# Ordering Pool's partial-partition memsets of the query tensor against neighbouring Pool work, with separate completion semaphores for the initial zeroing

A Trainium2 kernel in raw Bass, reviewed for correctness before it was run.

## The reference

~~~python
import numpy as np
import jax
import jax.numpy as jnp
def _softmax(x, axis=-1):
    return jax.nn.softmax(x, axis=axis)
def _gelu(x):
    return jax.nn.gelu(x, approximate=True)
def _silu(x):
    return jax.nn.silu(x)
def _sigmoid(x):
    return jax.nn.sigmoid(x)
def _layernorm(x, axis=-1, eps=1e-05):
    m = jnp.mean(x, axis=axis, keepdims=True)
    v = jnp.var(x, axis=axis, keepdims=True)
    return (x - m) / jnp.sqrt(v + eps)
def _scatter_add(tgt, idx, src, axis=0):
    return tgt.at[idx].add(src)
def _segment_sum(src, seg, n):
    return jax.ops.segment_sum(src, seg, n)
kernel_name = 'mk_sandwich_d1_jaxref_r8_2447eb'
def setup_inputs(seed: int=0):
    np.random.seed(seed)
    _w = jnp.asarray
    def _L0_attn_setup():
        import jax, jax.numpy as jnp
        import numpy as np
        EMBED_DIM = 256
        N_HEADS = 16
        HEAD_DIM = EMBED_DIM // N_HEADS
        B, T = (2, 256)
        def rope(x, pos):
            half = HEAD_DIM // 2
            freqs = 10000.0 ** (-jnp.arange(half, dtype=jnp.float32) / half)
            theta = pos[:, None].astype(jnp.float32) * freqs[None, :]
            sin = jnp.sin(theta)[None, None, :, :]
            cos = jnp.cos(theta)[None, None, :, :]
            x1 = x[..., 0::2]
            x2 = x[..., 1::2]
            return jnp.concatenate([x1 * cos - x2 * sin, x1 * sin + x2 * cos], axis=-1)
        key = jax.random.key(seed)
        k1, k2, k3, k4, k5 = jax.random.split(key, 5)
        bound_qkv = 1.0 / np.sqrt(EMBED_DIM)
        return {'x': jax.random.normal(k1, (B, T, EMBED_DIM), dtype=jnp.float32), 'w_qkv': jax.random.uniform(k2, (3 * EMBED_DIM, EMBED_DIM), minval=-bound_qkv, maxval=bound_qkv), 'b_qkv': jax.random.uniform(k3, (3 * EMBED_DIM,), minval=-bound_qkv, maxval=bound_qkv), 'w_out': jax.random.uniform(k4, (EMBED_DIM, EMBED_DIM), minval=-bound_qkv, maxval=bound_qkv), 'b_out': jax.random.uniform(k5, (EMBED_DIM,), minval=-bound_qkv, maxval=bound_qkv)}
    _L0_attn_in = _L0_attn_setup()
    def _L0_ffn_setup():
        import jax, jax.numpy as jnp
        import numpy as np
        B, S, D, H = (4, 256, 256, 1024)
        def fwht(x):
            orig_shape = x.shape
            n = orig_shape[-1]
            x = x.reshape(-1, n)
            h = 1
            while h < n:
                xb = x.reshape(-1, n // (2 * h), 2, h)
                a = xb[:, :, 0, :]
                b = xb[:, :, 1, :]
                x = jnp.stack([a + b, a - b], axis=2).reshape(-1, n)
                h *= 2
            scale = jnp.asarray(1.0 / np.sqrt(n), dtype=x.dtype)
            return (x * scale).reshape(orig_shape)
        key = jax.random.key(seed)
        kx, k1, k2, k3 = jax.random.split(key, 4)
        x = jax.random.normal(kx, (B, S, D), dtype=jnp.float32)
        W1 = jax.random.normal(k1, (H, D), dtype=jnp.float32) * (1.0 / np.sqrt(D))
        W2 = jax.random.normal(k2, (D, H), dtype=jnp.float32) * (1.0 / np.sqrt(H))
        W3 = jax.random.normal(k3, (H, D), dtype=jnp.float32) * (1.0 / np.sqrt(D))
        return {'x': x, 'W1': W1, 'W2': W2, 'W3': W3}
    _L0_ffn_in = _L0_ffn_setup()
    _d = {'L0_attn_x': _L0_attn_in['x'], 'L0_attn_w_qkv': _L0_attn_in['w_qkv'], 'L0_attn_b_qkv': _L0_attn_in['b_qkv'], 'L0_attn_w_out': _L0_attn_in['w_out'], 'L0_attn_b_out': _L0_attn_in['b_out'], 'L0_ffn_W1': _L0_ffn_in['W1'], 'L0_ffn_W2': _L0_ffn_in['W2'], 'L0_ffn_W3': _L0_ffn_in['W3']}
    _x0 = _d['L0_attn_x']
    _d['L0_attn_x'] = jax.random.normal(jax.random.fold_in(jax.random.key(seed), 1), (4, 512, 256), dtype=_x0.dtype)
    del _x0
    return _d
def reference(L0_attn_x, L0_attn_w_qkv, L0_attn_b_qkv, L0_attn_w_out, L0_attn_b_out, L0_ffn_W1, L0_ffn_W2, L0_ffn_W3):
    def _L0_attn_ref(x, w_qkv, b_qkv, w_out, b_out):
        import jax, jax.numpy as jnp
        import numpy as np
        EMBED_DIM = 256
        N_HEADS = 16
        HEAD_DIM = EMBED_DIM // N_HEADS
        B, T = (2, 256)
        def rope(x, pos):
            half = HEAD_DIM // 2
            freqs = 10000.0 ** (-jnp.arange(half, dtype=jnp.float32) / half)
            theta = pos[:, None].astype(jnp.float32) * freqs[None, :]
            sin = jnp.sin(theta)[None, None, :, :]
            cos = jnp.cos(theta)[None, None, :, :]
            x1 = x[..., 0::2]
            x2 = x[..., 1::2]
            return jnp.concatenate([x1 * cos - x2 * sin, x1 * sin + x2 * cos], axis=-1)
        Bn, Tn, D = x.shape
        qkv = x @ w_qkv.T + b_qkv
        q, k, v = jnp.split(qkv, 3, axis=-1)
        def reshape(t):
            return t.reshape(Bn, Tn, N_HEADS, HEAD_DIM).transpose(0, 2, 1, 3)
        q, k, v = map(reshape, (q, k, v))
        pos = jnp.arange(Tn)
        q = rope(q, pos)
        k = rope(k, pos)
        scale = HEAD_DIM ** (-0.5)
        attn = jnp.einsum('bhqd,bhkd->bhqk', q, k) * scale
        causal = jnp.triu(jnp.ones((Tn, Tn), dtype=bool), k=1)
        attn = jnp.where(causal[None, None], -jnp.inf, attn)
        attn = jax.nn.softmax(attn, axis=-1)
        out = jnp.einsum('bhqk,bhkd->bhqd', attn, v)
        out = out.transpose(0, 2, 1, 3).reshape(Bn, Tn, D)
        return out @ w_out.T + b_out
    def _L0_ffn_ref(x, W1, W2, W3):
        import jax, jax.numpy as jnp
        import numpy as np
        B, S, D, H = (4, 256, 256, 1024)
        def fwht(x):
            orig_shape = x.shape
            n = orig_shape[-1]
            x = x.reshape(-1, n)
            h = 1
            while h < n:
                xb = x.reshape(-1, n // (2 * h), 2, h)
                a = xb[:, :, 0, :]
                b = xb[:, :, 1, :]
                x = jnp.stack([a + b, a - b], axis=2).reshape(-1, n)
                h *= 2
            scale = jnp.asarray(1.0 / np.sqrt(n), dtype=x.dtype)
            return (x * scale).reshape(orig_shape)
        up_gate = jnp.einsum('bsd,hd->bsh', x, W1)
        up_lin = jnp.einsum('bsd,hd->bsh', x, W3)
        hidden = jax.nn.silu(up_gate) * up_lin
        hidden = fwht(hidden)
        out = jnp.einsum('bsh,dh->bsd', hidden, W2)
        return out
    x = L0_attn_x
    x = x + _layernorm(_L0_attn_ref(_layernorm(x, axis=-1), L0_attn_w_qkv, L0_attn_b_qkv, L0_attn_w_out, L0_attn_b_out), axis=-1)
    x = x + _layernorm(_L0_ffn_ref(_layernorm(x, axis=-1), L0_ffn_W1, L0_ffn_W2, L0_ffn_W3), axis=-1)
    return x
_drawn_inputs = setup_inputs
def setup_inputs(seed=0):
    import zlib
    import numpy as np
    out = dict(_drawn_inputs(seed))
    spreads = {}
    factors = {}
    for name, (base, spread) in spreads.items():
        noise = np.random.default_rng([zlib.crc32(name.encode()), seed]).standard_normal(out[name].shape)
        drawn = base * np.exp(spread * noise) if base else spread * noise
        out[name] = jnp.asarray(drawn.astype(out[name].dtype))
    for name, factor in factors.items():
        out[name] = (out[name] * factor).astype(out[name].dtype)
    return out
~~~

## The kernel before

This version failed with a data race:

~~~text
RaceCondition: Serialization hazard (Pool instruction with Q7 core 0 writing SBUF partitions 32-47 then Pool instruction with Q7 core 2 writing SBUF partitions 32-47): the earlier instruction is Pool instruction #7 and engine Pool is only synchronized with Pool instructions through #6 when the current instruction issues; two Q7 cores both reading, or both writing, the same 16 SBUF partitions at the same time can corrupt data and hang the Pool engine (seen on trn2 hardware). Make the Pool engine wait for the earlier instruction's completion before it issues the current one.
Earlier instruction:
I-4038 :  PL Memset wait:S[s_pad_zeroed]>=1 out=[dt.float32@q_t_set+131072:[[4096, 16], [1, 4096]]] mode=Const constant=0  update:S[s_zeroed]++1
Current instruction:
I-4040 :  PL TensorTensor wait:S[s_var_x]>=9 out=[dt.float32@rstd_x_set:[[4, 128], [1, 4]]] in=[dt.float32@mv_x_set+1:[[8, 128], [2, 4]], dt.float32@minus_half_set:[[4, 128], [1, 4]]] op=AluOpType.pow  update:S[s_root_x]++1
~~~

Parts that the change does not touch are left out, as marked.

~~~python
from contextlib import ExitStack
import concourse.bass as bass
from concourse import mybir
F32 = mybir.dt.float32
F32R = mybir.dt.float32r
BF16 = mybir.dt.bfloat16
ALU = mybir.AluOpType
ACT = mybir.ActivationFunctionType
AX = mybir.AxisListType
BATCHES, TOKENS, DIM, HIDDEN, HEADS = 4, 512, 256, 1024, 16
HEAD = DIM // HEADS
P = 128
TILES = TOKENS // P
CH = DIM // P
HCH = HIDDEN // P
PAIRS = HEADS // 2
GROUPS = HEADS // 4
HALF = HEAD // 2
EPS = 1e-5
X_BANK = [0, 1, 2, 5]
H_BANK = [5, 3, 5, 3]
N_BANK = [5, 7, 5, 7]
Y_BANK = [6, 4]
PV_LAG = 6
SCALE = HEAD ** -0.5
W2_SCALE = HIDDEN ** -0.5
BLOCK = 4 * HEAD
MAX_AT = 2 * HEAD
Q_SLOTS = ((0, 0), (1, 0), (3, 1))
K_SLOTS = ((0, 0), (1, 1), (3, 0))
FETCHED = 16 * 2 * (len(Q_SLOTS) + len(K_SLOTS))
KEY_COL = [0, 512, 1024, 896]
P_COLS = 1280
UNITS = []
for _qt in range(TILES):
    _n = TILES // (_qt + 1)
    UNITS += [("scores", _qt, list(range(a, a + _n))) for a in range(0, PAIRS, _n)]
N_SCORES = len(UNITS)
for _qt in range(TILES):
    _last = max(i for i, u in enumerate(UNITS) if u[0] == "scores" and u[1] == _qt)
    UNITS.insert(min(_last + 3, len(UNITS)), ("turn", _qt, []))
N_UNITS = len(UNITS)
SCORE_NO = [sum(u[0] == "scores" for u in UNITS[:n]) for n in range(N_UNITS)]
# ... lines 44 to 48 left out
MIX = """o0 o1 d0 d1 n0 n1 q0 l0 l1 e0 c0 o2 d2 y0 o3 s0 n2 y1 l2 d3 s1 n3 y2 v0 l3 q1 r0 y3 s2 s3 e1 c1 t0
    v1 e2 c2 q2 R0 r1 R1 w0 R2 R3 t1 q3 w1 r2 e3 c3 N0 N1 N2 t2 r3 N3 t3 H0 L0 H1 L1 H2 L2 H3 L3 u0 u1
    u2 u3""".split()
FIRST_MIX = "e0 c0 q0 e1 c1 q1 r0 q2 t0 r1 e2 c2 q3 t1 e3 c3 r2 t2 r3 t3".split()
MIX_LAST = """o0 o1 d0 d1 n0 n1 l0 l1 o2 d2 y0 s0 n2 o3 y1 l2 d3 s1 n3 y2 v0 l3 y3 s2 s3 v1 R0 R1 w0 R2 R3 w1 N0
# ... lines 54 to 81 left out
UNITS_AFTER = [(0, 0, 0), (2, 1, 0), (2, 1, 0), (2, 1, 0), (2, 1, 0), (2, 1, 0), (2, 2, 0), (2, 2, 0), (0, 0, 1)]
STEPS, EARLY_UNITS = feed_forward_steps(UNITS_AFTER)
STEPS_LAST, _ = feed_forward_steps(None)
UNIT_BANKS = unit_banks(EARLY_UNITS)
FIRST_UNIT_BANKS = [4 + 2 * (n % 2) for n in range(N_UNITS - 1)] + [4]
PROBS = 10
FIRST_TRANSFORM = [-1, -1, -1, -1, -1, 2, 4, 7]
FIRST_W2_PARTS = [8, 11]
ROOT_AFTER = 5
EARLY_SEND = (False, False)
NORMS = {"x": range(4), "y0": range(2), "y1": range(2, 4), "h0": range(2), "h1": range(2, 4),
         "z0": range(2), "z1": range(2, 4)}
LN_STEPS = {n: 2 * len(r) + 1 for n, r in NORMS.items()}
def layer_kernel(nc, x, w_qkv, b_qkv, w_out, b_out, w1, w3, w2, rope, hadamard, eye, mask, selector, out):
    ctx = ExitStack()
    with ctx:
        def sb(name, shape, dt=F32):
            return ctx.enter_context(nc.sbuf_tensor(name, shape, dt))
        def sem(name):
            return ctx.enter_context(nc.semaphore(name))
# ... lines 102 to 111 left out
        mask_row = sb("mask_row", [P, TOKENS], BF16)
        q_t = sb("q_t", [P, PAIRS, TOKENS], F32R)
        k_t = sb("k_t", [P, PAIRS, TOKENS], F32R)
        xt = sb("xt", [P, 2, CH, TOKENS], F32R)
        sel = sb("sel", [P, PAIRS])
        masked_scores = sb("masked_scores", [P, 2, 2, TOKENS], BF16)
        v_t = sb("v_t", [P, TILES, HEADS, 2 * HEAD])
        def arena(name, words):
            start = nc.sbuf_base
# ... lines 121 to 134 left out
        gate = place("gate", [P, 2, TOKENS], word=6656)
        hid_s = place("hid_s", [P, 2, 2, TOKENS], F32R, word=7680)
        raw_bias = place("raw_bias", [P, 4 * DIM], word=9216)[:, :]
        bias_h = place("bias_h", [P, 4 * DIM], F32R, word=10240)[:, :]
        raw_wqkv = place("raw_wqkv", [P, CH * 3 * DIM], word=6656)[:, :]
        raw_wo = place("raw_wo", [P, CH * DIM], word=8192)[:, :]
        had = place("had", [P, P], word=11264)[:, :]
        had_s = place("had_s", [P, 2, P], F32R, word=11264 + P)
        mask_f = place("mask_f", [P, P], word=11264 + 3 * P)[:, :]
        place = arena("turned_arena", 2 * CH * TOKENS)
        xt2 = place("xt2", [P, 2, CH, TOKENS], F32R)
        raw_w1 = place("raw_w1", [P, CH * HIDDEN])[:, :]
        o_t = sb("o_t", [P, GROUPS, TOKENS])
        xa = sb("xa", [P, TILES, DIM])
        xy = sb("xy", [P, 2, TILES, DIM])
        xr, y = xy[:, 0, :, :], xy[:, 1, :, :]
        raw_w2 = o_t[:, :, :].rearrange("p a b -> p (a b)")
        raw_w3 = xy[:, :, :, :].rearrange("p a b c -> p (a b c)")
        maxima = sb("maxima", [P, 2, 2, PAIRS])
        max_s = sb("max_s", [P, 2, 2, MAX_AT], F32R)
        recip = sb("recip", [P, 2, HEADS])
        stats = {n: sb("stats_" + n, [P, len(r), 6]) for n, r in NORMS.items()}
        mv = {n: sb("mv_" + n, [P, len(r), 2]) for n, r in NORMS.items()}
        minus_half = sb("minus_half", [P, TILES])
        spare = sb("spare", [P, 1])
        rstd = {n: sb("rstd_" + n, [P, TILES]) for n in ("x", "y", "h", "z")}
        shift = {n: sb("shift_" + n, [P, TILES]) for n in ("x", "y", "h", "z")}
        scratch = nc.dram_tensor("qk_scratch", [2, 2 * DIM, TOKENS], F32, kind="Internal").ap()
        q_words, k_words = q_t[:, :, :].bitcast(F32), k_t[:, :, :].bitcast(F32)
        ps = ctx.enter_context(nc.psum_tensor("ps", [P, 8, 512], F32))
        names = """x_in w_qkv_in eye_in selector_in bias_in const_in w2_in w_in xr_in
            scratch_in scratch_in_late qk_in qk_in_late out_sent
            split_h split_l w2_h w2_l made_sel zeroed eyes_made half_made mask_made bias_h bias_l had_made
            transformed transformed_h transformed_l ones_made
            var_x var_y0 var_y1 var_h0 var_h1 var_z0 var_z1 ln_x ln_y0 ln_y1 ln_h0 ln_h1 ln_z0 ln_z1
            root_x root_y0 root_y1 root_h0 root_h1 root_z0 root_z1
            norm_x turned_x xt_h xt_l qk_done v_done qk_copied v_copied roped_c roped_s rotated
            turned_qk qk_h qk_l cutting scored maxed max_h max_l max_turned rows_even rows_odd rows_zeroed pad_zeroed
            st_done exp_done masked pv_done o_copied
            turned_o recips normed turned_n on_h on_l y_done resid norm_h turned_h xt2_h xt2_l
            up_done silu_done hidden hid_h hid_l down_half down_done norm_z final""".split()
        S = {n: sem("s_" + n) for n in names}
        block = ctx.enter_context(nc.Block())
        def bank(n, cols=512):
            return ps[:, n, 0:cols]
        def triple(eng, o, lhs, rhs, first, last, skip=False):
            for n, (i, j) in enumerate(((0, 0), (0, 1), (1, 0))):
                ins = eng.matmul(o, lhs(i), rhs(j), start=first and n == 0, stop=last and n == 2,
                                 skip_group_check=skip)
            return ins
        @block.sync
        def _(sp):
            def load_x(b):
                xv = x[bass.ds(b * TOKENS, TOKENS), :].rearrange("(t p) d -> p t d", p=P)
                sp.dma_start(xa[:, :, :], xv).then_inc(S["x_in"], 16)
            def load_xr(b):
                xv = x[bass.ds(b * TOKENS, TOKENS), :].rearrange("(t p) d -> p t d", p=P)
                sp.dma_start(xr, xv).then_inc(S["xr_in"], 16)
            def pack_qk(b, early_send):
                def halves(half):
                    return slice(half * TOKENS // 2, (half + 1) * TOKENS // 2)
                def send(half):
                    for s, done in ((0, "qk_h"), (1, "qk_l")):
                        sp.wait_ge(S[done], b * TILES + (half + 1) * TILES // 2)
                        sp.dma_start(scratch[s, :, halves(half)].rearrange("(c p) t -> p c t", p=P),
                                     qk_s[:, s, :, halves(half)].bitcast(F32))\
                          .then_inc(S["scratch_in" if half == 0 else "scratch_in_late"], 16)
                def fetch_k(half):
                    c = halves(half)
                    sp.wait_ge(S["scratch_in" if half == 0 else "scratch_in_late"], b * 32 + 32)
                    for slot, ks in K_SLOTS:
                        kp = scratch[ks, DIM:2 * DIM, c].rearrange("(a e p) t -> e p a t", e=2, p=HEAD)
                        for e in range(2):
                            row = BLOCK * e + HEAD * slot
                            sp.dma_start(k_words[row:row + HEAD, :, c], kp[e])\
                              .then_inc(S["qk_in" if half == 0 else "qk_in_late"], 16)
                def fetch_q(half):
                    c = halves(half)
                    for slot, qs in Q_SLOTS:
                        qp = scratch[qs, 0:DIM, c].rearrange("(a e p) t -> e p a t", e=2, p=HEAD)
                        for e in range(2):
                            row = BLOCK * e + HEAD * slot
                            sp.dma_start(q_words[row:row + HEAD, :, c], qp[e])\
                              .then_inc(S["qk_in" if half == 0 else "qk_in_late"], 16)
# ... lines 219 to 234 left out
            for e in range(2):
                for half in range(2):
                    row = BLOCK * e + MAX_AT + PAIRS * half
                    sp.dma_start(sel[row:row + PAIRS, :], selector[HEADS * half:HEADS * half + PAIRS, 0:PAIRS])\
                      .then_inc(S["selector_in"], 16)
            load_x(0)
# ... lines 241 to 255 left out
            load_x(1)
            sp.wait_ge(S["split_l"], 4)
            load_xr(0)
            pack_qk(1, EARLY_SEND[1])
# ... lines 260 to 271 left out
        def _(pe):
# ... lines 273 to 301 left out
            def score_unit(b, n, banks):
                kind, qt, pairs = UNITS[n]
                before = [i for i in range(n) if banks[i] == banks[n]]
                if n == 0:
                    pe.wait_ge(S["qk_in"], (b + 1) * FETCHED)
                    if b:
                        pe.wait_ge(S["rows_zeroed"], 2 * b)
                    pe.wait_ge(S["qk_l"], b * TILES + TILES)
                if kind == "scores" and qt == TILES // 2 and pairs[0] == 0:
# ... lines 311 to 320 left out
                if kind == "turn":
                    pe.wait_ge(S["max_l"], b * TILES + qt + 1)
                    pe.transpose(ps[0:BLOCK, banks[n], 0:P].bitcast(F32R), max_s[:, qt % 2, :, :].rearrange("p e r -> p (e r)"),
                                 ident_r[:, :]).then_inc(S["max_turned"], 1)
                    return
                keys = (qt + 1) * P
                for i, a in enumerate(pairs):
                    for e in range(2):
                        rows = slice(BLOCK * e, BLOCK * e + BLOCK)
                        ins = pe.matmul(ps[:, banks[n] + e, i * keys:(i + 1) * keys], q_t[rows, a, qt * P:qt * P + P],
                                        k_t[rows, a, 0:keys], start=(i == 0), stop=(i == len(pairs) - 1),
                                        skip_group_check=True)
                ins.then_inc(S["scored"], 1)
            def score_t(b, h):
                rows = slice(BLOCK * (h % 2), BLOCK * (h % 2) + BLOCK)
                if h >= 2:
                    pe.wait_ge(S["exp_done"], b * HEADS + h - 1)
                for kt in range(TILES):
                    col = 3 * (h % 2) * 512 + KEY_COL[kt]
                    n = TOKENS - kt * P
                    ins = pe.matmul(ps[:, col // 512, col % 512:col % 512 + n], k_t[rows, h // 2, kt * P:kt * P + P],
                                    q_t[rows, h // 2, kt * P:TOKENS], start=(kt != 3), stop=(kt != 1), skip_group_check=True)
                ins.then_inc(S["st_done"], 1)
            def values(b, g, kt):
                if kt == 0:
                    if g == 0:
                        pe.wait_ge(S["norm_z"], b * TILES + TILES)
                    pe.wait_ge(S["masked"], b * HEADS + 4 * g + 4)
                    if g >= 2:
                        pe.wait_ge(S["o_copied"], b * GROUPS + g - 1)
# ... lines 351 to 357 left out
            def attend(b, ahead):
                pe.wait_ge(S["maxed"], (b + 1) * N_SCORES)
                for h in range(HEADS + PV_LAG):
                    if h < 4:
                        pe.wait_ge(S["rows_odd" if h % 2 else "rows_even"], 2 * (b + 1) * TILES - 1 + h // 2)
                    if h < HEADS:
                        score_t(b, h)
                    if h == HEADS + 1 and ahead:
                        pe.wait_ge(S["exp_done"], b * HEADS + HEADS)
                        for t in range(TILES):
                            turn_x(b + 1, t)
# ... lines 369 to 439 left out
                if t == TILES - 1:
                    ins.then_inc(S["down_done"], 1)
            def feed_forward(b, steps):
                for kind, n, i in steps:
                    if kind == "up":
                        up(b, n, i)
                    elif kind == "down":
                        down(b, n, i)
                    elif kind == "unit":
                        score_unit(b + 1, n, UNIT_BANKS)
            def transform(c):
                for i in range(HCH):
                    sign = bin(i & c).count("1") % 2
                    for s in range(2):
                        ins = pe.matmul(ps[:, c // 2, (c % 2) * DIM:(c % 2) * DIM + DIM], had_s[:, sign, :],
                                        w2_s[:, s, i, :], start=(c % 2 == 0 and i == 0 and s == 0),
                                        stop=(c % 2 == 1 and i == HCH - 1 and s == 1), skip_group_check=True)
                ins.then_inc(S["transformed"], 1)
            pe.wait_ge(S["eye_in"], 16)
            for t in range(TILES):
                turn_x(0, t)
            pe.wait_ge(S["split_l"], 1)
            pe.wait_ge(S["bias_h"], 2)
            pe.wait_ge(S["bias_l"], 1)
            mix(-1, FIRST_MIX)
            pe.wait_ge(S["had_made"], 2)
            pe.wait_ge(S["w2_l"], 1)
            pe.wait_ge(S["v_copied"], TILES)
            for c in range(HCH):
                if FIRST_TRANSFORM[c] < 0:
                    transform(c)
            pe.wait_ge(S["eyes_made"], 1)
            pe.wait_ge(S["zeroed"], 2)
            pe.wait_ge(S["pad_zeroed"], 1)
            pe.wait_ge(S["made_sel"], 4)
            for n in range(N_UNITS):
                score_unit(0, n, FIRST_UNIT_BANKS)
                for c in range(HCH):
                    if FIRST_TRANSFORM[c] == n:
                        transform(c)
            pe.wait_ge(S["ones_made"], 1)
            pe.wait_ge(S["split_l"], 4)
            pe.wait_ge(S["transformed_l"], 1)
            for b in range(BATCHES - 1):
                attend(b, True)
                mix(b, MIX)
                feed_forward(b, STEPS)
            attend(BATCHES - 1, False)
            mix(BATCHES - 1, MIX_LAST)
            feed_forward(BATCHES - 1, STEPS_LAST)
        @block.scalar
        def _(act):
            def high(b, t, turned, src, dst, done):
                act.wait_ge(S[turned], b * TILES + t + 1)
                act.activation(dst, src, ACT.Copy).then_inc(S[done], 1)
            def two(src):
                return src.rearrange("p (c n) -> p c n", n=P)
            def xt_high(b, t):
                high(b, t, "turned_x", two(ps[:, X_BANK[t], 0:DIM]), xt[:, 0, :, t * P:t * P + P], "xt_h")
            def qk_high(b, t):
                high(b, t, "turned_qk", two(ps[:, 7, :]), qk_s[:, 0, :, t * P:t * P + P], "qk_h")
            def copy_qkv(b, t):
                act.wait_ge(S["qk_done"], b * TILES + t + 1)
                if t >= 2:
                    act.wait_ge(S["roped_s"], b * TILES + t - 1)
                    act.wait_ge(S["roped_c"], b * TILES + t - 1)
                act.activation(qk_b[:, t % 2, :], bank(t % 2), ACT.Copy).then_inc(S["qk_copied"], 1)
                act.wait_ge(S["v_done"], b * TILES + t + 1)
                act.activation(v_t[:, t, :, 0:HEAD], ps[:, 2, 0:DIM].rearrange("p (h d) -> p h d", h=HEADS), ACT.Copy)\
                   .then_inc(S["v_copied"], 1)
            def exps(b, h):
                if h >= PROBS:
                    act.wait_ge(S["pv_done"], b * GROUPS + (h - PROBS) // 4 + 1)
                act.wait_ge(S["st_done"], b * HEADS + h + 1)
                src = ps[:, 3 * (h % 2):3 * (h % 2) + 3, :].rearrange("p a n -> p (a n)")[:, 0:P_COLS]
                act.activation(probs[:, h % PROBS, :], src, ACT.Exp, scale=SCALE).then_inc(S["exp_done"], 1)
# ... lines 516 to 525 left out
            def score_unit(b, n, banks):
                kind, qt, pairs = UNITS[n]
                if kind == "turn":
                    act.wait_ge(S["max_turned"], b * TILES + qt + 1)
                    for first, count in ((0, 1), (1, PAIRS - 1)):
                        for e, done in ((0, "rows_even"), (1, "rows_odd")):
                            if e == 0 or qt < TILES - 1:
                                row = BLOCK * e + MAX_AT
                                act.activation(q_t[row:row + 2 * PAIRS, first:first + count, qt * P:qt * P + P],
                                               ps[MAX_AT * e:MAX_AT * e + 2 * PAIRS, banks[n], 0:P].unsqueeze(1)
                                               .broadcast_to([2 * PAIRS, count, P]), ACT.Copy).then_inc(S[done], 1)
                elif pairs[-1] == PAIRS - 1:
                    act.wait_ge(S["maxed"], b * N_SCORES + SCORE_NO[n] + 1)
                    if qt >= 2:
                        act.wait_ge(S["max_turned"], b * TILES + qt - 1)
                    act.activation(max_s[:, qt % 2, :, 0:PAIRS], maxima[:, qt % 2, :, :], ACT.Copy).then_inc(S["max_h"], 1)
            def mix(b, order):
                for m in order:
# ... lines 544 to 566 left out
            def split(w, raw):
                act.activation(w[:, 0, :, :].rearrange("p c n -> p (c n)"), raw, ACT.Copy).then_inc(S["split_h"], 1)
            def select(n):
                rows = slice(BLOCK * (n % 2) + MAX_AT, BLOCK * (n % 2) + MAX_AT + 2 * PAIRS)
                a = slice(4 * (n // 2), 4 * (n // 2) + 4)
                act.activation(k_t[rows, a, :], sel[rows, a].unsqueeze(2).broadcast_to([2 * PAIRS, 4, TOKENS]),
                               ACT.Copy).then_inc(S["made_sel"], 1)
            act.wait_ge(S["selector_in"], 64)
            select(0)
# ... lines 576 to 578 left out
            act.wait_ge(S["bias_in"], 32)
            act.activation(bias_h, raw_bias, ACT.Copy).then_inc(S["bias_h"], 1)
            act.activation(bias_s[0:P // 2, :], raw_bias[0:P // 2, :], ACT.Copy)
            act.wait_ge(S["eye_in"], 16)
            act.activation(sixty_fourth[:, :], ident[:, :], ACT.Identity, scale=0.0, bias=2.0 / P).then_inc(S["bias_h"], 1)
            for t in range(TILES):
                xt_high(0, t)
            act.wait_ge(S["w2_in"], 16)
            act.activation(w2_s[:, 0, :, :].rearrange("p c n -> p (c n)"), raw_w2, ACT.Copy).then_inc(S["w2_h"], 1)
            mix(-1, FIRST_MIX)
            act.wait_ge(S["w_in"], 48)
# ... lines 590 to 601 left out
            def iteration(b, order, steps):
                for h in range(HEADS):
                    exps(b, h)
                if order is MIX:
# ... lines 606 to 614 left out
        def _(pool):
            def root(b, which):
                tiles = slice(NORMS[which][0], NORMS[which][-1] + 1)
                r, s = rstd[which[0]][:, tiles], shift[which[0]][:, tiles]
                pool.wait_ge(S["var_" + which], (b + 1) * LN_STEPS[which])
                pool.tensor_tensor(r, mv[which][:, :, 1], minus_half[:, tiles], ALU.pow)\
                    .then_inc(S["root_" + which], 1)
                pool.wait_ge(S["root_" + which], b + 1)
                pool.tensor_tensor(s, mv[which][:, :, 0], r, ALU.mult)\
                    .then_inc(S["ln_" + which], 1)
                if which[0] == "z":
                    pool.wait_ge(S["ln_" + which], 2 * b + 1)
                    pool.tensor_tensor(s, s, shift["y"][:, tiles], ALU.add).then_inc(S["ln_" + which], 1)
            def rope_products(b, t):
                pool.wait_ge(S["qk_copied"], b * TILES + t + 1)
                src = qk_b[:, t % 2, :].rearrange("p (h e i) -> p h e i", e=2, i=HALF)
                tab = rope_t[:, t, :, :].rearrange("p a (e i) -> p a e i", e=2)
                if t >= 1:
                    pool.wait_ge(S["rotated"], b * TILES + t)
                o = rot_s.rearrange("p (h e i) -> p h e i", e=2, i=HALF)
                for e in range(2):
                    ins = pool.tensor_tensor(o[:, :, e, :], src[:, :, 1 - e, :],
                                             tab[:, 1, e, :].unsqueeze(1).broadcast_to([P, 2 * HEADS, HALF]), ALU.mult)
                ins.then_inc(S["roped_s"], 1)
            def hid_low(b, a):
                pool.wait_ge(S["hid_h"], b * HCH + a + 1)
                pool.tensor_tensor(hid_s[:, a % 2, 1, :], gate[:, a % 2, :], hid_s[:, a % 2, 0, :].bitcast(F32),
                                   ALU.subtract).then_inc(S["hid_l"], 1)
            def max_low(b, n):
                kind, qt, pairs = UNITS[n]
                if kind == "scores" and pairs[-1] == PAIRS - 1:
                    pool.wait_ge(S["max_h"], b * TILES + qt + 1)
                    pool.tensor_tensor(max_s[:, qt % 2, :, PAIRS:2 * PAIRS], maxima[:, qt % 2, :, :],
                                       max_s[:, qt % 2, :, 0:PAIRS].bitcast(F32), ALU.subtract).then_inc(S["max_l"], 1)
            def zero_rows(b):
                pool.wait_ge(S["st_done"], (b + 1) * HEADS)
                for e in range(2):
                    row = BLOCK * e + MAX_AT
                    pool.memset(q_t[row:row + 2 * PAIRS, :, :].bitcast(F32), 0.0).then_inc(S["rows_zeroed"], 1)
            def cut(b, h):
                pool.wait_ge(S["exp_done"], b * HEADS + h + 1)
                pool.sem_inc(S["cutting"], 1)
                head = probs[:, h % PROBS, :]
                v = bass.AP(tensor=head.tensor, offset=head.offset, ap=[head.ap[0], [512, 3], [1, P]])
                pool.affine_select(out=v, in_=v, compare_op=ALU.is_ge, fill=0.0, base=0,
                                   pattern=[[0, 3], [1, P]], channel_multiplier=-1)
                v = head[:, KEY_COL[3]:KEY_COL[3] + P]
                pool.affine_select(out=v, in_=v, compare_op=ALU.is_ge, fill=0.0, base=0,
                                   pattern=[[1, P]], channel_multiplier=-1).then_inc(S["masked"], 1)
            def iteration(b, order, steps):
                for h in range(HEADS):
                    cut(b, h)
                    if h == ROOT_AFTER and order is MIX:
                        root(b + 1, "x")
                if order is MIX:
                    zero_rows(b)
                for m in order:
                    if m[0] == "e":
                        rope_products(b + 1, int(m[1]))
                    elif m[0] in "vw":
                        root(b, {"v": "y", "w": "h"}[m[0]] + m[1])
                for kind, n, i in steps:
                    if kind == "gate":
                        hid_low(b, n)
                    elif kind == "unit":
                        max_low(b + 1, n)
                    elif kind == "ln_z":
                        root(b, "z%d" % i)
            pool.memset(minus_half[:, :], -0.5).then_inc(S["half_made"], 1)
            pool.wait_ge(S["half_made"], 1)
            pool.memset(max_s[:, :, :, :].bitcast(F32), 0.0).then_inc(S["pad_zeroed"], 1)
            pool.wait_ge(S["pad_zeroed"], 1)
            pool.memset(q_t[MAX_AT:MAX_AT + 2 * PAIRS, :, :].bitcast(F32), 0.0).then_inc(S["zeroed"], 1)
            root(0, "x")
            pool.wait_ge(S["const_in"], 48)
            for m in FIRST_MIX:
                if m[0] == "e":
                    rope_products(0, int(m[1]))
            for n, (w, raw) in enumerate(((wo_s, raw_wo), (w3_s, raw_w3))):
                pool.wait_ge(S["split_h"], n + 3)
                pool.tensor_tensor(w[:, 1, :, :].rearrange("p c n -> p (c n)"), raw,
                                   w[:, 0, :, :].rearrange("p c n -> p (c n)").bitcast(F32), ALU.subtract)\
                    .then_inc(S["split_l"], 1)
            for n in range(N_UNITS):
                max_low(0, n)
            for b in range(BATCHES - 1):
                iteration(b, MIX, STEPS)
            iteration(BATCHES - 1, MIX_LAST, STEPS_LAST)
        @block.vector
        def _(dve):
            def tile_stats(which, t, src):
                dve.bn_stats(stats[which][:, t - NORMS[which][0], :], src).then_inc(S["var_" + which], 1)
            def variance(b, which):
                done, tiles, steps = S["var_" + which], len(NORMS[which]), LN_STEPS[which]
                for n in range(tiles):
                    dve.wait_ge(done, b * steps + n + 1)
                    dve.bn_aggr(mv[which][:, n, :], stats[which][:, n, :]).then_inc(done, 1)
                dve.wait_ge(done, b * steps + 2 * tiles)
                dve.tensor_scalar(mv[which][:, :, 1], mv[which][:, :, 1], EPS, None, ALU.add).then_inc(done, 1)
            def low(b, t, ready, src, h, dst, done):
                dve.wait_ge(S[ready], b * TILES + t + 1)
                dve.tensor_tensor(dst, src, h.bitcast(F32), ALU.subtract).then_inc(S[done], 1)
            def two(src):
                return src.rearrange("p (c n) -> p c n", n=P)
            def xt_low(b, t):
# ... lines 720 to 724 left out
            def rope_cos(b, t):
# ... lines 726 to 728 left out
                dve.tensor_tensor(rot[:, t % 2, :].rearrange("p (h e) -> p h e", e=HEAD),
                                  qk_b[:, t % 2, :].rearrange("p (h e) -> p h e", e=HEAD),
                                  rope_t[:, t, 0, :].unsqueeze(1).broadcast_to([P, 2 * HEADS, HEAD]), ALU.mult)\
                   .then_inc(S["roped_c"], 1)
            def rotate(b, t):
# ... lines 734 to 736 left out
            def score_unit(b, n, banks):
                kind, qt, pairs = UNITS[n]
                if kind == "turn":
                    if qt == TILES - 1:
                        dve.wait_ge(S["max_turned"], b * TILES + qt + 1)
                        row = BLOCK + MAX_AT
                        for first, count in ((0, 1), (1, PAIRS - 1)):
                            dve.tensor_copy(q_t[row:row + 2 * PAIRS, first:first + count, qt * P:qt * P + P],
                                            ps[MAX_AT:MAX_AT + 2 * PAIRS, banks[n], 0:P].unsqueeze(1)
                                            .broadcast_to([2 * PAIRS, count, P])).then_inc(S["rows_odd"], 1)
                    return
                dve.wait_ge(S["scored"], b * N_SCORES + SCORE_NO[n] + 1)
# ... lines 749 to 768 left out
            def sums(b, t):
                if t == 0:
                    dve.wait_ge(S["xr_in"], (b + 1) * 16)
                dve.wait_ge(S["turned_o"], b * TILES + t + 1)
                src = ps[:, 3 + t % 2, :].rearrange("p (h d) -> p h d", h=HEADS)
                dve.reciprocal(recip[:, t % 2, :], src[:, :, HEAD]).then_inc(S["recips"], 1)
            def quotient(b, t):
                dve.wait_ge(S["recips"], b * TILES + t + 1)
                src = ps[:, 3 + t % 2, :].rearrange("p (h d) -> p h d", h=HEADS)
                dve.tensor_tensor(y[:, t, :].rearrange("p (h d) -> p h d", h=HEADS), src[:, :, 0:HEAD],
                                  recip[:, t % 2, :].unsqueeze(2).broadcast_to([P, HEADS, HEAD]), ALU.mult)\
                   .then_inc(S["normed"], 1)
            def projected(t):
# ... lines 782 to 837 left out
                        dve.wait_ge(S["ln_z%d" % (i // 2)], 2 * b + 2)
                        dve.scalar_tensor_tensor(out=y[:, i, :], in0=ps[:, 6 + i // 2, (i % 2) * DIM:(i % 2) * DIM + DIM],
                                                 scalar=rstd["z"][:, i:i + 1], in1=xr[:, i, :],
                                                 op0=ALU.mult, op1=ALU.add).then_inc(S["norm_z"], 1)
                    elif kind == "final":
                        dve.wait_ge(S["norm_z"], b * TILES + TILES + i + 1)
                        dve.tensor_scalar(y[:, i, :], y[:, i, :], shift["z"][:, i:i + 1], None, ALU.subtract)\
                           .then_inc(S["final"], 1)
            def layer_x(b):
                dve.wait_ge(S["x_in"], (b + 1) * 16)
                for t in range(TILES):
                    tile_stats("x", t, xa[:, t, :])
                variance(b, "x")
            def iteration(b, order, steps):
                if order is MIX:
                    layer_x(b + 1)
                copy_o(b, 0)
                if order is MIX:
                    norm_x(b + 1)
                copy_o(b, 1)
                copy_o(b, 2)
                if order is MIX:
                    for t in range(TILES):
                        xt_low(b + 1, t)
                copy_o(b, 3)
                mix(b, order)
                feed_forward(b, steps)
            def split(w, raw, n):
                dve.wait_ge(S["split_h"], n)
                dve.tensor_tensor(w[:, 1, :, :].rearrange("p c n -> p (c n)"), raw,
                                  w[:, 0, :, :].rearrange("p c n -> p (c n)").bitcast(F32), ALU.subtract)\
                   .then_inc(S["split_l"], 1)
            dve.memset(q_t[BLOCK + MAX_AT:BLOCK + MAX_AT + 2 * PAIRS, :, :].bitcast(F32), 0.0).then_inc(S["zeroed"], 1)
            dve.memset(v_t[:, :, :, HEAD:2 * HEAD], 1.0).then_inc(S["ones_made"], 1)
            layer_x(0)
            split(wqkv_s, raw_wqkv, 1)
            norm_x(0)
            dve.wait_ge(S["bias_h"], 1)
            for t in range(TILES):
                xt_low(0, t)
            dve.tensor_tensor(bias_s[P // 2:P, :], raw_bias[P // 2:P, :], bias_h[P // 2:P, :].bitcast(F32), ALU.subtract)\
               .then_inc(S["bias_l"], 1)
            dve.wait_ge(S["const_in"], 48)
            dve.tensor_copy(had_s[:, 0, :], had).then_inc(S["had_made"], 1)
            dve.tensor_scalar(had_s[:, 1, :], had, -1.0, None, ALU.mult).then_inc(S["had_made"], 1)
            dve.wait_ge(S["w2_h"], 1)
            dve.tensor_tensor(w2_s[:, 1, :, :].rearrange("p c n -> p (c n)"), raw_w2,
                              w2_s[:, 0, :, :].rearrange("p c n -> p (c n)").bitcast(F32), ALU.subtract)\
               .then_inc(S["w2_l"], 1)
            mix(-1, FIRST_MIX)
            dve.tensor_copy(ident_r[:, :], ident[:, :]).then_inc(S["eyes_made"], 1)
            dve.memset(mask_row[:, 0:TOKENS - P], 0.0).then_inc(S["mask_made"], 1)
            dve.tensor_copy(mask_row[:, TOKENS - P:], mask_f).then_inc(S["mask_made"], 1)
            dve.wait_ge(S["mask_made"], 2)
            split(w1_s, raw_w1, 2)
            for n in range(N_UNITS):
                score_unit(0, n, FIRST_UNIT_BANKS)
                if n == FIRST_W2_PARTS[1]:
                    dve.wait_ge(S["transformed_h"], 1)
                    dve.scalar_tensor_tensor(out=w2_s[:, 1, :, :].rearrange("p c n -> p (c n)"),
                                             in0=ps[:, 0:4, :].rearrange("p a n -> p (a n)"), scalar=W2_SCALE,
                                             in1=w2_s[:, 0, :, :].rearrange("p c n -> p (c n)").bitcast(F32),
                                             op0=ALU.mult, op1=ALU.subtract).then_inc(S["transformed_l"], 1)
            for b in range(BATCHES - 1):
                iteration(b, MIX, STEPS)
            iteration(BATCHES - 1, MIX_LAST, STEPS_LAST)
def kernel(**inputs):
# ... lines 905 to 908 left out
    g = {k.split("L0_")[1]: np.asarray(v) for k, v in inputs.items()}
    order = np.arange(3 * DIM).reshape(3, HEADS, HALF, 2)
    order = np.concatenate([order[:2].transpose(0, 1, 3, 2).reshape(-1), order[2].reshape(-1)])
    theta = np.arange(TOKENS, dtype=np.float32)[:, None] * (
# ... lines 913 to 915 left out
    while had.shape[0] < P:
        had = np.block([[had, had], [had, -had]]).astype(np.float32)
    sel = np.zeros((2, HEADS, HEADS), np.float32)
    sel[:] = -np.eye(HEADS, dtype=np.float32)
    arrays = {
        "x": g["attn_x"].reshape(BATCHES * TOKENS, DIM),
# ... lines 922 to 931 left out
        "mask": np.triu(np.full((P, P), -1e30, np.float32), 1),
        "selector": sel.reshape(2 * HEADS, HEADS),
    }
    arrays = {f"in_{k}": np.ascontiguousarray(v) for k, v in arrays.items()}
    args = [nc.dram_tensor(k, a.shape, mybir.dt.from_np(a.dtype), kind="ExternalInput").ap() for k, a in arrays.items()]
    out = nc.dram_tensor("out_0", (BATCHES * TOKENS, DIM), F32, kind="ExternalOutput").ap()
# ... lines 938 to 941 left out
~~~

## The change

The kernel runs a transformer layer over four batches, with softmax maxima carried as extra rows of `q_t` at partitions 32–47 and 96–111. These rows are zeroed before each batch's score pass. A 16-partition Pool memset at partition 32 runs on a different Q7 core from the one that serves those partitions in 128-partition instructions, so the change makes Pool wait for completion before and after each such memset. The shared `zeroed` semaphore becomes `zeroed_even` (Pool) and `zeroed_odd` (Vector), so that Pool can wait for its own increment alone.

~~~diff
--- before.py
+++ after.py
@@ -163,9 +163,9 @@
         q_words, k_words = q_t[:, :, :].bitcast(F32), k_t[:, :, :].bitcast(F32)
         ps = ctx.enter_context(nc.psum_tensor("ps", [P, 8, 512], F32))
         names = """x_in w_qkv_in eye_in selector_in bias_in const_in w2_in w_in xr_in
             scratch_in scratch_in_late qk_in qk_in_late out_sent
-            split_h split_l w2_h w2_l made_sel zeroed eyes_made half_made mask_made bias_h bias_l had_made
+            split_h split_l w2_h w2_l made_sel zeroed_even zeroed_odd eyes_made half_made mask_made bias_h bias_l had_made
             transformed transformed_h transformed_l ones_made
             var_x var_y0 var_y1 var_h0 var_h1 var_z0 var_z1 ln_x ln_y0 ln_y1 ln_h0 ln_h1 ln_z0 ln_z1
             root_x root_y0 root_y1 root_h0 root_h1 root_z0 root_z1
             norm_x turned_x xt_h xt_l qk_done v_done qk_copied v_copied roped_c roped_s rotated
@@ -468,9 +468,10 @@
             for c in range(HCH):
                 if FIRST_TRANSFORM[c] < 0:
                     transform(c)
             pe.wait_ge(S["eyes_made"], 1)
-            pe.wait_ge(S["zeroed"], 2)
+            pe.wait_ge(S["zeroed_even"], 1)
+            pe.wait_ge(S["zeroed_odd"], 1)
             pe.wait_ge(S["pad_zeroed"], 1)
             pe.wait_ge(S["made_sel"], 4)
             for n in range(N_UNITS):
                 score_unit(0, n, FIRST_UNIT_BANKS)
@@ -647,11 +648,13 @@
                     pool.tensor_tensor(max_s[:, qt % 2, :, PAIRS:2 * PAIRS], maxima[:, qt % 2, :, :],
                                        max_s[:, qt % 2, :, 0:PAIRS].bitcast(F32), ALU.subtract).then_inc(S["max_l"], 1)
             def zero_rows(b):
                 pool.wait_ge(S["st_done"], (b + 1) * HEADS)
+                pool.wait_ge(S["masked"], (b + 1) * HEADS)
                 for e in range(2):
                     row = BLOCK * e + MAX_AT
                     pool.memset(q_t[row:row + 2 * PAIRS, :, :].bitcast(F32), 0.0).then_inc(S["rows_zeroed"], 1)
+                    pool.wait_ge(S["rows_zeroed"], 2 * b + e + 1)
             def cut(b, h):
                 pool.wait_ge(S["exp_done"], b * HEADS + h + 1)
                 pool.sem_inc(S["cutting"], 1)
                 head = probs[:, h % PROBS, :]
@@ -683,9 +686,10 @@
             pool.memset(minus_half[:, :], -0.5).then_inc(S["half_made"], 1)
             pool.wait_ge(S["half_made"], 1)
             pool.memset(max_s[:, :, :, :].bitcast(F32), 0.0).then_inc(S["pad_zeroed"], 1)
             pool.wait_ge(S["pad_zeroed"], 1)
-            pool.memset(q_t[MAX_AT:MAX_AT + 2 * PAIRS, :, :].bitcast(F32), 0.0).then_inc(S["zeroed"], 1)
+            pool.memset(q_t[MAX_AT:MAX_AT + 2 * PAIRS, :, :].bitcast(F32), 0.0).then_inc(S["zeroed_even"], 1)
+            pool.wait_ge(S["zeroed_even"], 1)
             root(0, "x")
             pool.wait_ge(S["const_in"], 48)
             for m in FIRST_MIX:
                 if m[0] == "e":
@@ -866,9 +870,9 @@
                 dve.wait_ge(S["split_h"], n)
                 dve.tensor_tensor(w[:, 1, :, :].rearrange("p c n -> p (c n)"), raw,
                                   w[:, 0, :, :].rearrange("p c n -> p (c n)").bitcast(F32), ALU.subtract)\
                    .then_inc(S["split_l"], 1)
-            dve.memset(q_t[BLOCK + MAX_AT:BLOCK + MAX_AT + 2 * PAIRS, :, :].bitcast(F32), 0.0).then_inc(S["zeroed"], 1)
+            dve.memset(q_t[BLOCK + MAX_AT:BLOCK + MAX_AT + 2 * PAIRS, :, :].bitcast(F32), 0.0).then_inc(S["zeroed_odd"], 1)
             dve.memset(v_t[:, :, :, HEAD:2 * HEAD], 1.0).then_inc(S["ones_made"], 1)
             layer_x(0)
             split(wqkv_s, raw_wqkv, 1)
             norm_x(0)
~~~

## The check

The check is the build for the chip, then a run in the instruction-level simulator with its race detector on. The run must end, and the outputs must be finite and agree with the reference within bounds. The ways it can end:

A. it passes
B. a data race: two accesses to the same memory (SBUF, PSUM or DRAM) that nothing orders, a PSUM bank conflict among them
C. a semaphore race: a wait that different increments can meet, or an increment or clear that is not ordered with a wait and can change what the wait sees
D. deadlock or hang: instructions wait on each other for ever, whether the build finds the cycle, the simulator stops, or the run times out
E. NaN or inf turns up in an output or on the way
F. wrong values: finite, but they differ from the reference by more than the check allows
G. a read of memory that was never written or still holds another tile's data, or an access out of bounds
H. the build refuses the kernel: no space, an operand or instruction that the hardware rules do not allow, or a check of the builder such as low-precision accumulation
I. the chip stops the program with an error

## The review, before the run

The reported hazard needs two Pool instructions that reach the same 16 partitions through different Q7 cores, with no completion wait between them. The first question is therefore which Pool instructions do not span 128 partitions. In the code shown there are two sites: the start-up memset of `q_t[MAX_AT:MAX_AT + 2 * PAIRS]` (rows 32–47) and the pair in `zero_rows` (rows 32–47 and 96–111). `root`, `rope_products`, `hid_low`, `max_low`, `cut` and the Pool weight splits all use 128 partitions.

**Start-up site.** The instruction in front is the `max_s` memset, and `pool.wait_ge(S["pad_zeroed"], 1)` already separates the two. Behind it, `pool.wait_ge(S["zeroed_even"], 1)` now precedes `root(0, "x")`. That is exactly the pair in the error message. Only this memset increments `zeroed_even`, so the wait cannot be met by anything else. On the old shared `zeroed`, the Vector memset could have met a wait for 1.

**`zero_rows`, front edge.** The last Pool datapath instruction is the second `affine_select` of `cut(b, 15)`, which increments `masked`. Sixteen cuts per batch give 16(b+1), and the new wait is `(b + 1) * HEADS`. It is met only when that last instruction completes. The first, unsignalled `affine_select` and `root(b + 1, "x")` at h = 5 lie earlier in the same queue.

**`zero_rows`, middle and back edge.** `rows_zeroed` takes two increments per batch. The waits are 2b+1 after the first memset and 2b+2 after the second, so they are exact for b = 0, 1, 2. The next Pool instruction is in `rope_products(b + 1, 0)`, behind the second wait. The last batch does not call `zero_rows`.

**Deadlock.** Every new Pool wait is on an increment from an instruction already issued on Pool. No new wait on another engine is added there. PE replaces one wait for 2 with two waits for 1, and both producers sit at the start of their streams.

**`q_t` across engines.**
- Pool's memset follows `st_done >= (b + 1) * HEADS`, so PE has finished reading `q_t` in `score_t`.
- PE's next scores wait for `rows_zeroed >= 2*b`. The ACT and DVE row writes follow `max_turned`, which comes later still.
- The Q DMAs use slots 0, 1 and 3, which are rows 0–31 and 48–63 of each block. They never touch the zeroed rows.

**Semaphores with two producers.**
- `rows_odd` takes six increments from ACT and two from DVE per batch, and PE waits for 8(b+1)−1. ACT's turn for qt = 2 is unit 18. Its `max_h` for qt = 3 is at unit 24, and that feeds `max_l`, then the PE turn, then DVE. ACT's six therefore always come first.
- `split_l` is raised by DVE and Pool. PE's wait for 1 precedes the QKV work that Pool's splits depend on through `qk_copied`, so only DVE can meet it.

**Other checks.**
- The semaphore list grows from 101 to 102 names, below the 256 on the core, of which some are reserved.
- The diff renames both increments and the PE wait. No other use of `zeroed` appears in the code shown.
- `root` waits between its dependent Pool steps, and `minus_half` is waited for through `half_made`.
- `max_s` is wholly zeroed before use, so the 64-column transpose reads no unwritten pad.
- Shapes, dtypes and arithmetic do not change.

**Least trust.** The Pool stream around `zero_rows` deserves the least trust, because the earlier run stopped at Pool instruction #7 and nothing later was exercised by it. The counts there close. What remains is code outside the change: the omitted lines, such as whatever supplies the first four counts that `values(0, 0, ...)` needs on `norm_z`.

Chances: A 0.80, B 0.08, C 0.02, D 0.02, E 0.01, F 0.04, G 0.01, H 0.01, I 0.01.

Forecast: A

## The result

The version failed with a data race.

~~~text
PsumBankConflict: PSUM bank conflict (core 0): PE WRITE(ps) and the earlier Activation READ(ps) both use PSUM bank 4, partitions 0-31, and nothing orders them: the earlier instruction is Activation instruction #47 and engine PE is only synchronized with Activation instructions through #46. Two engines may not access one 2048-byte PSUM bank within the same 32-partition quadrant at the same time, reads included and whether or not their bytes overlap (here partitions 0-15 on Activation and 0-127 on PE): the bank is one single-ported RAM per partition and the hardware does not arbitrate. On trn2 the NEFF runs to completion and NRT reports TRAINIUM_NC_ERROR_TYPE_PSUM_COLLISION (NRT_EXEC_COMPLETED_WITH_ERR, code 1004), a colliding read can return corrupted data and a colliding Activation or DVE write is mostly dropped; measured for every pairing of a PE write, an Activation read or write and a DVE read or write in one block, clean across quadrants and across banks. Order the two with a semaphore wait, or put them on different banks. (neuron-cc's scheduler fences such pairs, in a pass concourse does not run; Tile serializes the accesses to each PSUM bank.)
Prior Instruction I-3439 : ACT Activation out=[dt.float32r@q_t_set+131968:[[4096, 16], [512, 7], [1, 128]]] in=[dt.float32@ps_set+2048:[[4096, 16], [0, 7], [1, 128]], 0, 1, 0] func=ActivationFunctionType.Copy  update:S[s_rows_even]++1
Current Instruction I-600 :  PE Matmult out=[dt.float32@ps_set+2048:[[4096, 128], [1, 384]]] in=[dt.float32r@q_t_set+262272:[[4096, 64], [1, 384]], dt.float32r@k_t_set+262272:[[4096, 64], [1, 128]]] start_tensor_calc=True stop_tensor_calc=False tile_size=(64, 128) tile_position=(64, 0) 
~~~

## The repair

A later version passed the same check. Against the failing version:

~~~diff
--- before.py
+++ after.py
@@ -352,20 +352,23 @@
                     h = 4 * g + j
                     ins = pe.matmul(ps[32 * j:32 * j + 32, 6 + g % 2, kt * P:TOKENS], v_t[:, kt, h, :],
                                     probs[:, h % PROBS, KEY_COL[kt]:KEY_COL[kt] + TOKENS - kt * P],
                                     start=(kt == 0), stop=(kt == TILES - 1), skip_group_check=True)
                 if kt == TILES - 1:
                     ins.then_inc(S["pv_done"], 1)
             def attend(b, ahead):
                 pe.wait_ge(S["maxed"], (b + 1) * N_SCORES)
                 for h in range(HEADS + PV_LAG):
-                    if h < 4:
-                        pe.wait_ge(S["rows_odd" if h % 2 else "rows_even"], 2 * (b + 1) * TILES - 1 + h // 2)
+                    if h == 0:
+                        pe.wait_ge(S["rows_even"], 2 * (b + 1) * TILES - 1)
+                    if h == 1:
+                        pe.wait_ge(S["rows_even"], 2 * (b + 1) * TILES)
+                        pe.wait_ge(S["rows_odd"], 2 * (b + 1) * TILES)
                     if h < HEADS:
                         score_t(b, h)
                     if h == HEADS + 1 and ahead:
                         pe.wait_ge(S["exp_done"], b * HEADS + HEADS)
                         for t in range(TILES):
                             turn_x(b + 1, t)
                     if h >= PV_LAG:
                         values(b, (h - PV_LAG) // 4, (h - PV_LAG) % 4)
             def turn_o(b, t):
~~~

## Why

**The two instructions.** The ACT read writes `q_t_set+131968`. A row of `q_t` has 4096 words, so this is row 32, word 896, which is pair 1 at query tile 3 (512 + 384). With seven copies, it is the `first=1`, `e=0` trip of ACT's turn for `qt = 3`, the second and last `rows_even` increment of that turn. Its source is `ps_set+2048`, which is bank 4, partitions 0–15.

The PE matmul reads `q_t_set+262272`: row 64, pair 0, word 128. It writes 384 columns of bank 4. That is `score_t(b, 1)` at `kt = 1`: `col = 3 * (h % 2) * 512 + KEY_COL[kt]` gives 1536 + 512 = 2048. The `kt = 0` matmul before it goes to bank 3, so `kt = 1` is the first write of head 1 into bank 4.

The last unit is the turn for `qt = 3`, and `FIRST_UNIT_BANKS` ends in `[4]`. This points to batch 0. It also fits #47: by the same turn of batch 1, ACT has more than 47 activations behind it in the lines shown.

**Why nothing orders them.** `rows_even` gets two increments per turn, eight per batch. `attend` waits with

`pe.wait_ge(S["rows_odd" if h % 2 else "rows_even"], 2 * (b + 1) * TILES - 1 + h // 2)`

In batch 0 that is `rows_even >= 7` at h = 0, `rows_odd >= 7` at h = 1, `rows_even >= 8` at h = 2 and `rows_odd >= 8` at h = 3. The seventh `rows_even` is the single-pair copy for `qt = 3`, and the eighth is the seven-pair copy. When head 1 issues, PE therefore knows of ACT through #46 only, while #47 may still be reading bank 4.

For `q_t` alone the counts suffice: heads 0 and 1 read pair 0, which the seventh increments cover. They do not cover PSUM. Head 0 writes banks 0–2, but head 1 writes banks 3–5 and so takes over the bank that held the turned maxima.

**A second pair.** DVE's last `rows_odd` copy reads partitions 32–47 of the same bank. Head 1 waits for only seven of eight `rows_odd`, so that read is unordered too. The run stopped on the ACT pair and did not report this one.

**The repair.** At `h == 1` PE now waits for `2 * (b + 1) * TILES` on both semaphores. The `rows_even` wait orders #47 before the reported matmul, and the `rows_odd` wait does the same for DVE's copy. These are completion waits on the readers, so they cure the race. The `h == 0` wait keeps its old value, 7 in batch 0, which is enough there because the last turn is in bank 4 and head 0 stays in banks 0–2. The separate waits at h = 2 and 3 disappear because the h = 1 waits are at least as strong.

The change under review does not cause the failure. The lines of `attend`, the turn copies and `FIRST_UNIT_BANKS` are the same in the kernel before it, whose run stopped at the Pool race. The new run reports a PSUM conflict and no Pool race, but it too stopped early, so it does not exercise the later `zero_rows` calls. The repaired version, which keeps those waits, passed.

**Not settled.** The bank of the last turn in batches 1–3 comes from `UNIT_BANKS`, whose construction is left out. The repair's waits apply in every batch.

## On a chip

It could do harm on a chip: the Trainium skill's PSUM page reports that a TensorE write against a ScalarE read in one bank and quadrant at the same time raises `PSUM_COLLISION`, ends with status 1004 and can return wrong data. The code adds a plain overwrite hazard, since PE writes columns 0–383 over the columns 0–127 that ACT may still have to copy. Whether the two overlap in time in this kernel on a chip was not run.

## The review in hindsight

The Pool analysis held up: the next run got past the reported Pool race. The miss was forecasting A with 0.08 on B.

The step that fell short, though true as far as it goes and about `rows_odd` alone, is "PE waits for 8(b+1)−1 ... ACT's six therefore always come first." It checked which engine's increments could meet the wait and stopped there. It never asked what the missing eighth increment stands for, there or on `rows_even`. On `rows_even`, the semaphore of the reported pair, it is ACT's seven-pair copy, whose source `ps[MAX_AT * e:MAX_AT * e + 2 * PAIRS, banks[n], 0:P]` may still be being read. On `rows_odd` it is DVE's seven-pair copy from the same bank.

The section "`q_t` across engines" treated these copies only as writers of SBUF, and the review checked no PSUM bank at all. The lines needed were shown, ACT's copy loop and these three among them: `FIRST_UNIT_BANKS` ending in `[4]`, the wait with `- 1 + h // 2`, and `col = 3 * (h % 2) * 512 + KEY_COL[kt]`, which puts head 1 in banks 3–5.

"What remains is code outside the change: the omitted lines" was right about code outside the change but wrong about the omitted lines: the conflict sits in printed ones. The review itself noted that the earlier run stopped at Pool instruction #7 and exercised nothing later, which was a reason to check the untouched engines for races as well.

## What to carry to other kernels

When a wait is set below the full count so that a consumer may start early, list what the missing increments stand for: a copy that has not signalled still holds its source PSUM bank as well as its destination. Check the consumer's output banks against that source, not only its inputs against the destination. When a run stopped at an early race, unchanged code behind that point has not been cleared, so review its banks afresh. A PSUM bank counts as in use per 32-partition quadrant, reads included.
